# A change to a kernel

A Trainium2 kernel in Tile for eight cores. Each change is traced through the code before it is run; then its result is given, and at the end why.

## The inputs

From the reference program:

~~~python
kernel_name = 'mk_sandwich_d2_jaxref_r8_ad9cd8'
~~~

The reference program's inputs, by name, type and shape, before any split over the cores:

~~~text
L0_attn_x: bfloat16 [1, 2048, 128]
L0_attn_W_qkv: bfloat16 [128, 384]
L0_attn_b_qkv: bfloat16 [384]
L0_attn_W_proj: bfloat16 [128, 128]
L0_attn_b_proj: bfloat16 [128]
L0_ffn_wi: bfloat16 [512, 128]
L0_ffn_bi: bfloat16 [512]
L0_ffn_wo: bfloat16 [128, 512]
L0_ffn_bo: bfloat16 [128]
L0_ffn_lora_A: bfloat16 [8, 16, 128]
L0_ffn_lora_B: bfloat16 [8, 512, 16]
L0_ffn_gate_w: bfloat16 [8, 128]
L0_ffn_gate_b: bfloat16 [8]
L1_attn_Wq: bfloat16 [128, 1024]
L1_attn_Wkv: bfloat16 [128, 2048]
L1_attn_Wo: bfloat16 [1024, 128]
L1_attn_bo: bfloat16 [128]
L1_attn_pre_proj: bfloat16 [16, 16]
L1_attn_post_proj: bfloat16 [16, 16]
L1_attn_mem_k: bfloat16 [16, 16, 64]
L1_attn_mem_v: bfloat16 [16, 16, 64]
L1_ffn_ln_w: bfloat16 [128]
L1_ffn_ln_b: bfloat16 [128]
L1_ffn_router_w: bfloat16 [128, 8]
L1_ffn_gate_w: bfloat16 [8, 128, 256]
L1_ffn_up_w: bfloat16 [8, 128, 256]
L1_ffn_down_w: bfloat16 [8, 256, 128]
L1_ffn_sh_gate: bfloat16 [128, 256]
L1_ffn_sh_up: bfloat16 [128, 256]
L1_ffn_sh_down: bfloat16 [256, 128]
~~~

## The kernel

This version passes the check below. Parts that the changes do not touch are left out, as marked.

~~~python
import math
import ml_dtypes
import numpy as np
import concourse.bass as bass
from concourse import mybir
ALU = mybir.AluOpType
AF = mybir.ActivationFunctionType
AX = mybir.AxisListType
BF = mybir.dt.bfloat16
F16 = mybir.dt.float16
F32 = mybir.dt.float32
ALL = [list(range(8))]
STAGE = 9
NEG = -59904.0
TOPK = 64
PROBES = 6
def how(it, h, r):
    if it in (15, 11):
        return "act" if r > 0 else "dve"
    if it == 7:
        return "act" if 0 < r < 4 else "dve"
    return "dve"
def _norm_isf(p):
    lo, hi = -8.0, 8.0
    for _ in range(80):
        m = (lo + hi) / 2
        if 0.5 * math.erfc(m / math.sqrt(2)) > p:
            lo = m
        else:
            hi = m
    return (lo + hi) / 2
def _consts():
    bf = ml_dtypes.bfloat16
    ident = np.eye(128, dtype=np.float32)
    dmat = np.eye(128, dtype=np.float32)
    dmat[0, :] = -1.0
# ... lines 37 to 53 left out
    iota8 = np.tile(np.arange(8, dtype=np.float32), (128, 1))
    zt = np.zeros((128, 32), np.float32)
    gt = np.zeros((128, 32), np.float32)
    for it in range(16):
        for p in range(128):
            i = it * 128 + p
            q = min(max(58.0 / (i + 1), 1e-3), 0.97)
            z = _norm_isf(q)
            zt[p, 2 * it:2 * it + 2] = z + (0.07 if it < 7 else 0.03)
            gt[p, 2 * it:2 * it + 2] = 0.95 * q / (63.5 * math.exp(-z * z / 2) / math.sqrt(2 * math.pi))
    short = (np.arange(128) < 47).astype(np.float32)[:, None]
    cf = np.concatenate([ident, bmask, bmask16, iota8, zt, gt, short], 1).astype(np.float32)
    return ident.astype(bf), cb, cs, cf
def input_shard_spec():
    ax = ("core_a", "core_b", "hbm")
    return {
        "L0_attn_x": (None, ax, None),
        "L1_attn_pre_proj": (None, ax),
        "L1_attn_mem_v": (ax, None, None),
    }
def kernel(tc, ins, outs):
    nc = tc.nc
    v, s, g, te = nc.vector, nc.scalar, nc.gpsimd, nc.tensor
# ... lines 77 to 83 left out
    with ExitStack() as es:
# ... lines 85 to 88 left out
        eps = cst.tile([128, 2], F32, name="eps")
        g.memset(eps[:], 1e-5)
        elog = cst.tile([128, 2], F32, name="elog")
        g.memset(elog[:], math.e)
        ones_r = cst.tile([1, 128], BF, name="ones_r")
        g.memset(ones_r[:], 1.0)
        ones_c = cst.tile([128, 1], BF, name="ones_c")
        g.memset(ones_c[:], 1.0)
        s.preload_act_table_set("natural_log_exp_and_others")
        x_bf = act.tile([128, 2, 128], BF, name="x_bf")
        nc.sync.dma_start(out=x_bf[:], in_=ins["L0_attn_x"][0].rearrange("(t p) d -> p t d", p=128))
        ident = cst.tile([128, 128], BF, name="ident")
        nc.scalar.dma_start(out=ident[:], in_=ci_d[:, :])
        ident = ident[:]
        wqkv = wp.tile([128, 384], BF, name="wqkv")
        nc.sync.dma_start(out=wqkv[:], in_=ins["L0_attn_W_qkv"][:, :])
        cf = cst.tile([128, cf_np.shape[1]], F32, name="cf")
        nc.sync.dma_start(out=cf[:], in_=cf_d[:, :])
        rows = cst.tile([1, 128 * 4 + 384 + 8], BF, name="rows")
# ... lines 108 to 112 left out
        brow = cst.tile([7, 128], BF, name="brow")
# ... lines 114 to 117 left out
        cs = cst.tile([16, cs_np.shape[1]], BF, name="cs")
        nc.sync.dma_start(out=cs[:], in_=cs_d[:, :])
        cb = cst.tile([128, cb_np.shape[1]], BF, name="cb")
        nc.sync.dma_start(out=cb[:], in_=cb_d[:, :])
        dmat, negm, negT = cb[:, 0:128], cb[:, 128:256], cb[:, 256:384]
        sel, esel, msel = cs[:, 0:1024], cs[:, 1024:2048], cs[:, 2048:2112]
        identf, bmask, bmask16 = cf[:, 0:128], cf[:, 128:256], cf[:, 256:272]
        iota8, zt, gt, short = cf[:, 272:280], cf[:, 280:312], cf[:, 312:344], cf[:, 344:345]
        wi_n = wp.tile([128, 4, 128], BF, name="wi_n")
        nc.sync.dma_start(out=wi_n[:], in_=ins["L0_ffn_wi"].rearrange("(c p) d -> p c d", p=128))
        la_n = wp.tile([128, 128], BF, name="la_n")
        nc.sync.dma_start(out=la_n[:], in_=ins["L0_ffn_lora_A"].rearrange("e r d -> (e r) d"))
        gw_n = wp.tile([8, 128], BF, name="gw_n")
        nc.sync.dma_start(out=gw_n[:], in_=ins["L0_ffn_gate_w"][:, :])
        lb_n = wp.tile([128, 4, 8, 16], BF, name="lb_n")
        for e in range(8):
            nc.gpsimd.dma_start(out=lb_n[:, :, e, :], in_=ins["L0_ffn_lora_B"][e].rearrange("(c p) r -> p c r", p=128))
        wo_n = wp.tile([128, 512], BF, name="wo_n")
        nc.sync.dma_start(out=wo_n[:], in_=ins["L0_ffn_wo"][:, :])
        wq_n = wp.tile([128, 1024], BF, name="wq_n")
        nc.sync.dma_start(out=wq_n[:], in_=ins["L1_attn_Wq"][:, :])
        wk_n = wp.tile([128, 1024], BF, name="wk_n")
        nc.sync.dma_start(out=wk_n[:], in_=ins["L1_attn_Wkv"][:, 0:1024])
        pid = nc.sync.partition_id()
        wv_n = wp.tile([128, 128], BF, name="wv_n")
        nc.sync.dma_start(out=wv_n[:], in_=ins["L1_attn_Wkv"][:, bass.ds(pid * 128 + 1024, 128)])
        pre_n = wp.tile([16, 2], BF, name="pre_n")
        nc.sync.dma_start(out=pre_n[:], in_=ins["L1_attn_pre_proj"][:, :])
        mk_n = wp.tile([16, 16, 64], BF, name="mk_n")
        nc.sync.dma_start(out=mk_n[:], in_=ins["L1_attn_mem_k"].rearrange("h m d -> m h d"))
        mvx = wp.tile([32, 2, 65], BF, name="mvx")
# ... lines 149 to 151 left out
        wo1 = wp.tile([128, 8, 128], BF, name="wo1")
        nc.sync.dma_start(out=wo1[:], in_=ins["L1_attn_Wo"].rearrange("(c p) d -> p c d", p=128))
        rw = wp.tile([128, 8], BF, name="rw")
        nc.sync.dma_start(out=rw[:], in_=ins["L1_ffn_router_w"][:, :])
        gw = wp.tile([128, 9, 256], BF, name="gw")
        nc.sync.dma_start(out=gw[:, 0:8, :], in_=ins["L1_ffn_gate_w"].rearrange("e h i -> h e i"))
        nc.sync.dma_start(out=gw[:, 8, :], in_=ins["L1_ffn_sh_gate"][:, :])
        uw = wp.tile([128, 9, 256], BF, name="uw")
        nc.sync.dma_start(out=uw[:, 0:8, :], in_=ins["L1_ffn_up_w"].rearrange("e h i -> h e i"))
        nc.sync.dma_start(out=uw[:, 8, :], in_=ins["L1_ffn_sh_up"][:, :])
        dw = wp.tile([128, 9, 2, 128], BF, name="dw")
# ... lines 163 to 165 left out
        def ln_stats(src):
            st = sm.tile([128, 2, 6], F32, name="lnst")
            mv = sm.tile([128, 2, 2], F32, name="lnmv")
            rs = sm.tile([128, 2], F32, name="lnrs")
            for t in range(2):
                v.bn_stats(st[:, t, :], src[:, t, :])
            for t in range(2):
                v.bn_aggr(mv[:, t, :], st[:, t, :])
            s.activation(rs[:], mv[:, :, 1], AF.Ln, bias=eps[:, 0:1])
            s.activation(rs[:], rs[:], AF.Exp, scale=-0.5)
            return mv, rs
        def ln(dst, src):
            mv, rs = ln_stats(src)
            for t in range(2):
                v.tensor_scalar(dst[:, t, :], src[:, t, :], mv[:, t, 0:1], rs[:, t:t + 1], op0=ALU.subtract, op1=ALU.mult)
        def ln_add(dst, src, res, name):
            tmp = act.tile([128, 2, 128], F32, name=name)
            ln(tmp, src)
            v.tensor_tensor(dst[:], tmp[:], res[:], op=ALU.add)
        def allgather(dst, src):
            with tc.collective(replica_groups=ALL, shared_outs=[dst], sems=1) as cc:
                (recv,) = cc.sems
                inc = cc.remote_dma_broadcast_einops(dst, src, remote_sem=recv, repeat="R p f -> S p R f")
                cc.wait_inc(recv, inc, acquire=[dst])
        def dump(t3):
            act = es.enter_context(tc.sbuf_pool(name="dump", bufs=1))
            ob = act.tile([128, 2, 128], BF, name="dumpb")
            v.tensor_copy(ob[:], t3[:])
            oa = act.tile([128, 8, 256], BF, name="dumpa")
            allgather(oa[:], ob[:].rearrange("p t d -> p (t d)"))
            nc.sync.dma_start(
                out=out.rearrange("o (r t p) d -> p (o r) t d", r=8, p=128),
                in_=oa[:].rearrange("p r (t d) -> p r t d", t=2))
        bcol = cst.tile([128, 8], F32, name="bcol")
        wcol = bcol
        x1 = act.tile([128, 2, 128], F32, name="x1")
        x2 = act.tile([128, 2, 128], F32, name="x2")
        x3 = act.tile([128, 2, 128], F32, name="x3")
        h3T = act.tile([128, 384], BF, name="h3T")
        xT = act.tile([128, 8, 384], BF, name="xT")
        Gk = act.tile([128, 2, 128], BF, name="Gk")
        Mk = act.tile([128, 32], BF, name="Mk")
        wvt = act.tile([128, 128], BF, name="wvt")
        with tc.psum_pool(name="ps1", bufs=1) as ps:
            def trans(src3, name, dst=None):
                p = ps.tile([128, 2, 128], BF, name="trp", bufs=1)
                for t in range(2):
                    te.transpose(p[:, t, :], src3[:, t, :], ident)
                d = act.tile([128, 256], BF, name=name) if dst is None else dst
                s.activation(d[:] if dst is None else d, p[:].rearrange("p t d -> p (t d)"), AF.Copy)
                return d
            h1 = act.tile([128, 2, 128], BF, name="h1")
            ln(h1, x_bf)
            h1T = trans(h1, "h1T")
            bp = ps.tile([128, 8], BF, name="misc")
# ... lines 221 to 223 left out
            qp = ps.tile([128, 256], F32, name="pa")
            te.matmul(qp[:], lhsT=wqkv[:, 0:128], rhs=h1T[:], start=True, stop=True)
            kvp = ps.tile([128, 2, 256], F32, name="pb")
# ... lines 227 to 229 left out
            ke = act.tile([128, 2, 128], F32, name="ke")
            v.tensor_scalar(ke[:], kvp[:, :, 0:128], 0.0, None, op0=ALU.min)
            s.activation(ke[:], ke[:], AF.Exp)
            pk = act.tile([128, 2, 128], BF, name="pk")
            v.scalar_tensor_tensor(pk[:], kvp[:, :, 0:128], 1.0, ke[:], op0=ALU.add, op1=ALU.max)
            vx = act.tile([128, 2, 129], BF, name="vx")
            g.memset(vx[:, :, 128:129], 1.0)
            s.activation(vx[:, :, 0:128], kvp[:, :, 128:256], AF.Copy)
            kv = ps.tile([128, 129], F32, name="pc")
            for t in range(2):
                te.matmul(kv[:], lhsT=pk[:, t, :], rhs=vx[:, t, :], start=(t == 0), stop=(t == 1))
            kvm = act.tile([128, 128], F32, name="kvm")
            v.tensor_tensor(kvm[:], kv[:, 0:128], bmask, op=ALU.mult)
            kvc = act.tile([128, 9], F32, name="kvc")
            v.tensor_copy(kvc[:, 8:9], kv[:, 128:129])
            v.tensor_reduce(kvc[:, 0:8], kvm[:].rearrange("p (h m) -> p m h", m=8), axis=AX.X, op=ALU.add)
            kvg = act.tile([128, 8, 9], F32, name="kvg")
            allgather(kvg[:], kvc[:])
            sc = ps.tile([128, 8, 2], F32, name="misc")
            for c in range(8):
                te.matmul(sc[:, c, :], lhsT=sel[0:16, c * 128:(c + 1) * 128], rhs=pre_n[:], start=True, stop=True)
            scs = wp.tile([128, 8, 2], F32, name="scs")
            v.tensor_scalar(scs[:], sc[:], 0.125, None, op0=ALU.mult)
            sWq = wp.tile([128, 2, 8, 128], BF, name="sWq")
            WkT = wp.tile([128, 8, 128], BF, name="WkT")
            for hf in range(2):
                wq = ps.tile([128, 4, 128], F32, name="pi", bufs=2)
# ... lines 257 to 260 left out
                wk = ps.tile([128, 4, 128], F32, name="pi", bufs=2)
# ... lines 262 to 264 left out
            mkp = ps.tile([128, 8, 16], BF, name="wtp")
            for c in range(8):
                te.transpose(mkp[:, c, :], mk_n[:, 2 * c:2 * c + 2, :].rearrange("m h d -> m (h d)"), ident[0:16, 0:16])
            mkT = wp.tile([128, 8, 16], BF, name="mkT")
            v.tensor_copy(mkT[:], mkp[:])
            gp = ps.tile([128, 2, 128], F32, name="pb")
# ... lines 271 to 274 left out
            mp = ps.tile([128, 32], F32, name="misc")
# ... lines 276 to 279 left out
            wvp = ps.tile([128, 128], F32, name="pc")
            te.matmul(wvp[:], lhsT=dmat, rhs=wv_n[:], start=True, stop=True)
            v.tensor_copy(wvt[:], wvp[:])
            qm = act.tile([128, 256], F32, name="qm")
            v.tensor_scalar(qm[:], qp[:], bcol[:, 0:1], 0.0, op0=ALU.add, op1=ALU.min)
            s.activation(qm[:], qm[:], AF.Exp)
            pq = act.tile([128, 256], BF, name="pq")
            v.scalar_tensor_tensor(pq[:], qp[:], bcol[:, 7:8], qm[:], op0=ALU.add, op1=ALU.max)
            kvs = act.tile([128, 9], F32, name="kvs")
            v.tensor_reduce(kvs[:], kvg[:].rearrange("p r f -> p f r"), axis=AX.X, op=ALU.add)
            kvb = act.tile([128, 144], BF, name="kvb")
# ... lines 291 to 293 left out
            ap_ = ps.tile([128, 2, 144], F32, name="pa")
            for t in range(2):
                te.matmul(ap_[:, t, :], lhsT=pq[:, t * 128:(t + 1) * 128], rhs=kvb[:], start=True, stop=True)
            den = act.tile([128, 2, 16], F32, name="den")
            v.tensor_scalar(den[:], ap_[:, :, 128:144], 1e-6, None, op0=ALU.add)
            v.reciprocal(den[:], den[:])
            at = act.tile([128, 2, 128], F32, name="at")
# ... lines 301 to 307 left out
            h2 = act.tile([128, 2, 128], BF, name="h2")
            ln(h2, x1)
            h2T = trans(h2, "h2T")
            gwT = wp.tile([128, 8], BF, name="gwT")
            wtp = ps.tile([128, 4, 128], BF, name="wtp")
            te.transpose(wtp[:, 0, 0:8], gw_n[:], ident[0:8, 0:8])
            v.tensor_copy(gwT[:], wtp[:, 0, 0:8])
            laT = wp.tile([128, 128], BF, name="laT")
            wtp = ps.tile([128, 4, 128], BF, name="wtp")
            te.transpose(wtp[:, 0, :], la_n[:], ident)
            s.activation(laT[:], wtp[:, 0, :], AF.Copy)
            wiT = wp.tile([128, 4, 128], BF, name="wiT")
            lbT = wp.tile([128, 4, 128], BF, name="lbT")
            woT = wp.tile([128, 4, 128], BF, name="woT")
            for dst, src in ((wiT, lambda c: wi_n[:, c, :]), (lbT, lambda c: lb_n[:, c, :, :].rearrange("p e r -> p (e r)")),
                             (woT, lambda c: wo_n[:, c * 128:(c + 1) * 128])):
                wtp = ps.tile([128, 4, 128], BF, name="wtp")
# ... lines 325 to 327 left out
            lg = ps.tile([128, 2, 8], F32, name="misc")
# ... lines 329 to 331 left out
            hap = ps.tile([128, 2, 128], F32, name="pc")
            for t in range(2):
                te.matmul(hap[:, t, :], lhsT=h2T[:, t * 128:(t + 1) * 128], rhs=laT[:], start=True, stop=True)
            lgs = act.tile([128, 2, 8], F32, name="lgs")
            v.tensor_copy(lgs[:], lg[:])
            m8 = act.tile([128, 2, 8], F32, name="m8")
            i8 = act.tile([128, 2, 8], mybir.dt.uint32, name="i8")
            i8f = act.tile([128, 2, 8], F32, name="i8f")
            oh = act.tile([128, 2, 2, 8], F32, name="oh")
            ex = act.tile([128, 2, 8], F32, name="ex")
            nm = act.tile([128, 2], F32, name="nm")
            vs = act.tile([128, 2], F32, name="vs")
# ... lines 344 to 347 left out
            hAm = act.tile([128, 2, 2, 128], BF, name="hAm")
# ... lines 349 to 353 left out
            hAp = ps.tile([128, 2, 256], BF, name="pb")
# ... lines 355 to 357 left out
            hAT = act.tile([128, 2, 256], BF, name="hAT")
# ... lines 359 to 364 left out
            e2 = act.tile([128, 2], F32, name="e2")
            v.tensor_tensor(e2[:], ex[:, :, 0], ex[:, :, 1], op=ALU.add)
            v.tensor_tensor(vs[:], vs[:], e2[:], op=ALU.mult)
            rl = act.tile([128, 4, 2, 256], BF, name="rl")
            for c in range(4):
                ip = ps.tile([128, 2, 256], F32, name="pi", bufs=2)
# ... lines 371 to 373 left out
                if c % 2 == 0:
                    s.activation(rl[:, c, :, :], ip[:], AF.Relu, bias=bcol[:, 1 + c:2 + c])
                else:
                    v.tensor_scalar(rl[:, c, :, :], ip[:], bcol[:, 1 + c:2 + c], 0.0, op0=ALU.add, op1=ALU.max)
            two_r = act.tile([1, 128], BF, name="two_r")
            g.memset(two_r[:], 2.0)
            fp = ps.tile([128, 2, 128], F32, name="pa")
            for t in range(2):
                te.matmul(fp[:, t, :], lhsT=two_r[:], rhs=bo0_r, start=True, stop=False)
                for c in range(4):
                    for j in range(2):
                        te.matmul(fp[:, t, :], lhsT=rl[:, c, j, t * 128:(t + 1) * 128], rhs=woT[:, c, :], start=False, stop=(c == 3 and j == 1))
            fo = act.tile([128, 2, 128], F32, name="fo")
            for t in range(2):
                v.tensor_scalar(fo[:, t, :], fp[:, t, :], vs[:, t:t + 1], None, op0=ALU.mult)
            ln_add(x2, fo, x1, "lt2")
            if STAGE == 2:
                dump(x2)
                return
            h3 = act.tile([128, 2, 128], BF, name="h3")
            g.memset(h3[:, :, 0:1], 1.0)
            mv, rs = ln_stats(x2)
            for t in range(2):
                v.tensor_scalar(h3[:, t, 1:128], x2[:, t, 1:128], mv[:, t, 0:1], rs[:, t:t + 1], op0=ALU.subtract, op1=ALU.mult)
            trans(h3, "h3T", dst=h3T[:, 0:256])
            m2 = ps.tile([128, 128], F32, name="pc")
            for t in range(2):
                te.matmul(m2[:], lhsT=h3[:, t, :], rhs=h3[:, t, :], start=(t == 0), stop=(t == 1))
            v.tensor_scalar(h3T[:, 256:384], m2[:], 1.0 / 256, None, op0=ALU.mult)
            allgather(xT[:], h3T[:])
        def xs(a, b):
            r = a // 256
            return xT[:, r, a - 256 * r:b - 256 * r]
        def xs2(a, b):
            return xT[:, a // 256:b // 256, 0:256]
        Qt = act.tile([128, 2, 2048], F16, name="Qt")
        Vx = act.tile([128, 16, 2, 65], BF, name="Vx")
        g.memset(Vx[:, :, :, 64:65], 1.0)
        g.memset(mvx[0:16, 0, 64:65], 1.0)
        onesm = act.tile([32, 1], BF, name="onesm")
        g.memset(onesm[:], 1.0)
        nc.sync.dma_start(out=mvx[16:32, 1, 64:65], in_=onesm[16:32, :])
        t0, sg, gs, mu, T = [{gi: act.tile([128, 8 if gi > 1 else 16], F32, name=f"{nm}{gi}") for gi in (3, 2, 1)}
                             for nm in ("t0_", "sg", "gs", "mu", "T")]
        def part(d, gi):
            return d[gi][:] if gi > 1 else d[1][:, 8 * gi:8 * gi + 8]
        M2 = act.tile([128, 128], F16, name="M2")
        pre = es.enter_context(tc.sbuf_pool(name="pre", bufs=2))
        es2 = ExitStack()
        sp = es2.enter_context(tc.sbuf_pool(name="sp", bufs=1))
        mp_ = es2.enter_context(tc.sbuf_pool(name="mkp", bufs=2))
        ep = es2.enter_context(tc.sbuf_pool(name="ep", bufs=3))
        WT = [16 + 128 * (it + 1) for it in range(16)]
        S16 = {}
        for it in range(16):
            for h in range(2):
                S16[it, h] = sp.tile([128, WT[it]], F16, name=f"S{it}_{h}")
        oT = act.tile([128, 2048], BF, name="oT")
        with tc.psum_pool(name="ps3", bufs=1) as ps:
            def big(shape, dt=F32):
                return ps.tile(shape, dt, name="big", bufs=3)
            mp = big([128, 128])
            for r in range(8):
                te.matmul(mp[:], lhsT=ident, rhs=xT[:, r, 256:384], start=(r == 0), stop=(r == 7))
            v.tensor_scalar(M2[:], mp[:], 0.125, None, op0=ALU.mult)
            def guess(b):
                c0, c1 = 512 * b, 512 * b + 512
                p = big([128, 2, 512])
                for h in range(2):
                    te.matmul(p[:, h, :], lhsT=Gk[:, h, :], rhs=xs2(c0, c1), start=True, stop=True)
                s.activation(Qt[:, :, c0:c1], p[:], AF.Copy)
                p = big([128, 2, 512])
                for h in range(2):
                    te.matmul(p[:, h, :], lhsT=M2[:], rhs=Qt[:, h, c0:c1], start=True, stop=True)
                prod = pre.tile([128, 2, 512], BF, name="prod")
                v.tensor_tensor(prod[:], p[:], Qt[:, :, c0:c1], op=ALU.mult)
                st = ps.tile([128, 2, 8], F32, name="acc0", bufs=1)
                for q in range(4):
                    for h in range(2):
                        u = 2 * q + h
                        te.matmul(st[:, 0, u:u + 1], lhsT=Qt[:, h, c0 + q * 128:c0 + (q + 1) * 128], rhs=M2[:, 0:1], start=True, stop=True)
                        te.matmul(st[:, 1, u:u + 1], lhsT=prod[:, h, q * 128:(q + 1) * 128], rhs=ones_c[:], start=True, stop=True)
                f = slice(8 * b, 8 * b + 8)
                mu_, sg_, t0_, T_, gs_ = [part(d, b) for d in (mu, sg, t0, T, gs)]
                v.tensor_copy(mu_, st[:, 0, :])
                v.tensor_tensor(sg_, mu_, mu_, op=ALU.mult)
                v.tensor_tensor(sg_, st[:, 1, :], sg_, op=ALU.subtract)
                v.tensor_scalar(sg_, sg_, 1e-20, None, op0=ALU.max)
                s.activation(sg_, sg_, AF.Ln)
                s.activation(sg_, sg_, AF.Exp, scale=0.5)
                v.tensor_tensor(t0_, sg_, zt[:, f], op=ALU.mult)
                v.tensor_tensor(T_, t0_, mu_, op=ALU.add)
                g.tensor_tensor(t0_, t0_, mu_, op=ALU.add)
                g.tensor_tensor(gs_, sg_, gt[:, f], op=ALU.mult)
            def values(q):
                p = big([128, 4, 2, 64])
                for t in range(4):
                    a = (q * 4 + t) * 128
                    te.matmul(p[:, t, :, :], lhsT=xs(a, a + 128), rhs=wvt[:], start=True, stop=True)
                s.activation(Vx[:, q * 4:q * 4 + 4, :, 0:64], p[:], AF.Copy)
            def scores(it, h):
                n = 128 * (it + 1)
                lq = Qt[:, h, it * 128:(it + 1) * 128]
                for c0 in range(0, n, 1024):
                    cw = min(1024, n - c0)
                    p = big([128, 1024])
                    for b0 in range(0, cw, 512):
                        bw = min(512, cw - b0)
                        last = c0 + b0 + bw == n
                        if last:
                            te.matmul(p[:, b0 + bw - 128:b0 + bw], lhsT=ident, rhs=negm, start=True, stop=False, skip_group_check=True)
                        k0 = c0 + b0
                        for k in range(k0, k0 + bw, 256) if bw % 256 else [None]:
                            if k is None:
                                te.matmul(p[:, b0:b0 + bw], lhsT=lq, rhs=xs2(k0, k0 + bw), start=not last, stop=True, skip_group_check=True)
                            else:
                                kw = min(256, k0 + bw - k)
                                te.matmul(p[:, b0 + k - k0:b0 + k - k0 + kw], lhsT=lq, rhs=xs(k, k + kw),
                                          start=not last, stop=True, skip_group_check=True)
                    ew = cw
                    if c0 + cw == n and cw < 1024:
                        te.matmul(p[:, cw:cw + 16], lhsT=xs(it * 128, it * 128 + 128), rhs=Mk[:, h * 16:h * 16 + 16],
                                  start=(cw % 512 == 0), stop=True, skip_group_check=True)
                        ew = cw + 16
                    s.activation(S16[it, h][:, c0:c0 + ew], p[:, 0:ew], AF.Copy)
                if n % 1024 == 0:
                    p = big([128, 16])
                    te.matmul(p[:], lhsT=xs(it * 128, it * 128 + 128), rhs=Mk[:, h * 16:h * 16 + 16], start=True, stop=True)
                    s.activation(S16[it, h][:, n:n + 16], p[:], AF.Copy)
            junk = act.tile([128, 2064], F16, name="junk")
            junka = act.tile([128, 2064], F16, name="junka")
            def exact_rows(h):
                S = S16[0, h]
                mm = sm.tile([128, 8], F32, name="xm")
                w2 = sm.tile([128, 144], F16, name="xw")
                src = S
                for r in range(8):
                    v.max(mm[:], src[:])
                    if r < 7:
                        v.match_replace(w2[:], mm[:], src[:], NEG)
                        src = w2
                mn = sm.tile([128, 144], F32, name="xmn")
                v.tensor_scalar(mn[:], S[:], -30000.0, 60000.0 * 2, op0=ALU.is_lt, op1=ALU.mult)
                v.tensor_tensor(mn[:], mn[:], S[:], op=ALU.add)
                lo = sm.tile([128, 1], F32, name="xlo")
                v.tensor_reduce(lo[:], mn[:], axis=AX.X, op=ALU.min)
                v.tensor_tensor(lo[:], lo[:], mm[:, 7:8], op=ALU.max)
                sl = sm.tile([128, 1], F32, name="xsl")
                v.tensor_scalar(sl[:], sg[1][:, h:h + 1], 0.002, None, op0=ALU.mult)
                v.tensor_tensor(T[1][:, h:h + 1], lo[:], sl[:], op=ALU.subtract)
            def search(b):
                lo_it, n = (4 * b, 8) if b > 1 else (0, 16)
                its = [it for it in range(lo_it + n // 2 - 1, lo_it - 1, -1) if it > 0]
                Tb = T[b]
                cp = act.tile([128, 2, n], F32, name=f"cp{b}")
                L = act.tile([128, 2, n], F32, name=f"L{b}")
                tp = act.tile([128, 2, n], F32, name=f"tp{b}")
                m = act.tile([128, 2, n], F32, name=f"m{b}")
                d = act.tile([128, n], F32, name=f"d{b}")
                w = act.tile([128, n], F32, name=f"w{b}")
                g.memset(L[:], -64.0)
                g.memset(tp[:], 0.0)
                if b == 1:
                    g.memset(cp[:], float(TOPK))
                cnt = cp[:, 0, :]
                for r in range(PROBES):
                    fp_, fq = None, []
                    for it in its:
                        W = WT[it]
                        for h in range(2):
                            q = 2 * (it - lo_it) + h
                            way = how(it, h, r)
                            if way == "act":
                                s.activation(junka[:, 0:W], S16[it, h][:], AF.Sign, bias=Tb[:, q:q + 1], scale=-1.0, accum_out=cp[:, 0, q:q + 1])
                            elif way == "dve":
                                v.tensor_scalar(junk[:, 0:W], S16[it, h][:], Tb[:, q:q + 1], None, op0=ALU.is_ge, op1=ALU.add,
                                                accum_out=cp[:, 0, q:q + 1])
                            else:
                                mk = mp_.tile([128, 1824], BF, name="mk")
                                v.tensor_scalar(mk[:, 0:W], S16[it, h][:], Tb[:, q:q + 1], None, op0=ALU.is_ge)
                                if fp_ is None:
                                    fp_ = ps.tile([128, 4, 128], F32, name=f"acc{b % 2}", bufs=1)
                                k = q - 2 * (min(i for i in its if how(i, 0, r) == "fold") - lo_it)
                                for c in range(0, W, 128):
                                    cw = min(128, W - c)
                                    te.matmul(fp_[:, k, 0:cw], lhsT=ident, rhs=mk[:, c:c + cw], start=(not fq and c == 0), stop=(c + 128 >= W),
                                              skip_group_check=True)
                                fq.append(q)
                    if fq:
                        v.tensor_reduce(cp[:, 0, min(fq):min(fq) + 4], fp_[:], axis=AX.X, op=ALU.add)
                    for it in its:
                        if how(it, 0, r) == "act":
                            q0 = 2 * (it - lo_it)
                            g.tensor_scalar(cp[:, 0, q0:q0 + 2], cp[:, 0, q0:q0 + 2], -0.5, WT[it] / 2, op0=ALU.mult, op1=ALU.add)
                    g.tensor_scalar(cp[:, 1, :], cnt, -1.0, 2.0 * TOPK, op0=ALU.mult, op1=ALU.add)
                    g.tensor_scalar(m[:], cp[:], TOPK - 0.25, 1.0, op0=ALU.is_ge, op1=ALU.mult)
                    u = sm.tile([128, 2, n], F32, name=f"u{b}")
                    g.tensor_tensor(u[:], tp[:], L[:], op=ALU.subtract)
                    g.tensor_tensor(u[:], u[:], m[:], op=ALU.mult)
                    g.tensor_tensor(L[:], L[:], u[:], op=ALU.add)
                    g.tensor_tensor(w[:], L[:, 0, :], L[:, 1, :], op=ALU.add)
                    g.tensor_scalar(w[:], w[:], -0.4, 2.0, op0=ALU.mult, op1=ALU.min)
                    g.tensor_tensor(m[:], L[:], w[:].unsqueeze(1).to_broadcast([128, 2, n]), op=ALU.add)
                    g.tensor_tensor(d[:], tp[:, 0, :], cnt, op=ALU.add)
                    g.tensor_tensor(d[:], d[:], m[:, 0, :], op=ALU.subtract)
                    g.tensor_scalar(d[:], d[:], -float(TOPK), 0.0, op0=ALU.add, op1=ALU.max)
                    g.tensor_tensor(d[:], d[:], m[:, 0, :], op=ALU.add)
                    g.tensor_tensor(w[:], d[:], m[:, 1, :], op=ALU.add)
                    g.tensor_scalar(w[:], w[:], 0.0, 1.0, op0=ALU.max, op1=ALU.mult)
                    g.tensor_tensor(tp[:, 0, :], d[:], w[:], op=ALU.subtract)
                    g.tensor_tensor(d[:], tp[:, 0, :], gs[b][:], op=ALU.mult)
                    g.tensor_tensor(Tb[:], d[:], t0[b][:], op=ALU.add)
                    if r < PROBES - 1:
                        g.tensor_scalar(tp[:, 1, :], tp[:, 0, :], -1.0, 0.0, op0=ALU.mult, op1=ALU.add)
                    yield
                if b == 1:
                    exact_rows(0)
                    exact_rows(1)
            def attend(gi):
                i0 = gi * 512
                tp = ps.tile([8, 128], F32, name="big", bufs=3)
                te.transpose(tp[:], part(T, gi), identf)
                tr = sm.tile([8, 128], F16, name="tr")
                s.activation(tr[:], tp[:], AF.Copy, scale=-1.0)
                for h in range(2):
                    nc.sync.dma_start(out=Qt[0:1, h, i0:i0 + 512], in_=tr[h::2, :])
                yield
                accs = [None, None]
                started = [False, False]
                for h in range(2):
                    accs[h] = ps.tile([128, 4, 65], F32, name=f"acc{h}", bufs=1)
                def av(h, lhs, it, rhs, last):
                    te.matmul(accs[h][:, it - 4 * gi, :], lhsT=lhs, rhs=rhs, start=not started[h], stop=last, skip_group_check=True)
                    started[h] = True
                def post(p, np_, n):
                    E = ep.tile([128, 1024], F16, name="E")
                    s.activation(E[0:np_, 0:n], p, AF.Exp)
                    A = ep.tile([128, 1024], F16, name="A")
                    v.tensor_scalar(A[0:np_, 0:n], E[0:np_, 0:n], 1.0, None, op0=ALU.max)
                    B = ep.tile([128, 1024], F16, name="B")
                    v.tensor_scalar(B[0:np_, 0:n], E[0:np_, 0:n], 1.0, 1.0, op0=ALU.is_ge, op1=ALU.subtract)
                    return A, B
                p = ps.tile([128, 1024], F32, name="big", bufs=3)
                te.matmul(p[0:32, 0:512], lhsT=Mk[:], rhs=xs2(i0, i0 + 512), start=True, stop=False)
                for h in range(2):
                    te.matmul(p[0:32, 0:512], lhsT=msel[0:1, 32 * h:32 * h + 32], rhs=Qt[0:1, h, i0:i0 + 512], start=False, stop=(h == 1))
                A, B = post(p[0:32, 0:512], 32, 512)
                for h in range(2):
                    for X in (A, B):
                        for it in range(4 * gi, 4 * gi + 4):
                            av(h, X[0:32, (it - 4 * gi) * 128:(it - 4 * gi + 1) * 128], it, mvx[:, h, :], False)
                for h in range(2):
                    segs = [[(2 * a, 0, 512), (2 * a + 1, 512, 512)] for a in range(2 * gi)]
                    b = 4 * gi
                    segs.append([(b, 0, 512), (b + 1, 512, 384), (b + 3, 896, 128)])
                    segs.append([(b + 2, 0, 256)])
                    for unit in segs:
                        p = ps.tile([128, 1024], F32, name="big", bufs=3)
                        n = 0
                        for jb, o, w in unit:
                            diag = jb >= b
                            if diag:
                                te.matmul(p[:, o:o + 128], lhsT=ident, rhs=negT, start=True, stop=False, skip_group_check=True)
                            te.matmul(p[:, o:o + w], lhsT=xs(jb * 128, (jb + 1) * 128), rhs=Qt[:, h, i0 + 512 - w:i0 + 512],
                                      start=not diag, stop=True, skip_group_check=True)
                            n = max(n, o + w)
                        A, B = post(p[:, 0:n], 128, n)
                        for jb, o, w in unit:
                            for X in (A, B):
                                for q in range(w // 128):
                                    it = 4 * gi + 4 - w // 128 + q
                                    last = X is B and jb == max(it if it < b + 3 else b + 2, b if it == b else 0)
                                    av(h, X[:, o + q * 128:o + (q + 1) * 128], it, Vx[:, jb, h, :], last)
                        yield
                ob = ep.tile([128, 4, 128], BF, name="ob")
                for h in range(2):
                    rc = sm.tile([128, 4], F32, name="rc")
                    v.reciprocal(rc[:], accs[h][:, :, 64])
                    v.tensor_tensor(ob[:, :, h * 64:h * 64 + 64], accs[h][:, :, 0:64], rc[:].unsqueeze(2).to_broadcast([128, 4, 64]), op=ALU.mult)
                op_ = ps.tile([128, 4, 128], BF, name="big", bufs=3)
                for q in range(4):
                    te.transpose(op_[:, q, :], ob[:, q, :], ident)
                s.activation(oT[:, i0:i0 + 512], op_[:].rearrange("p q f -> p (q f)"), AF.Copy)
            def emit_scores(gi):
                for it in range(4 * gi + 3, 4 * gi - 1, -1):
                    for h in range(2):
                        scores(it, h)
            def step(gen, n=1):
                for _ in range(n):
                    next(gen, None)
            def drain(gen):
                for _ in gen:
                    pass
            guess(3)
            for h in range(2):
                scores(15, h)
            guess(2)
            for it in range(14, 7, -1):
                for h in range(2):
                    scores(it, h)
            guess(1)
            guess(0)
            s3, s2, s1 = [search(b) for b in (3, 2, 1)]
            for r in range(PROBES):
                step(s3)
                if r == 1:
                    emit_scores(1)
                    emit_scores(0)
                    for q in range(4):
                        values(q)
                step(s2)
                if r > 3:
                    step(s1)
            drain(s3)
            drain(s2)
            a3, a2, a1, a0 = [attend(gi) for gi in (3, 2, 1, 0)]
            step(a3)
            step(s1)
            step(a3, 3)
            step(a2)
            for r in range(PROBES):
                step(s1)
                step(a3, 4)
            drain(a3)
            step(a2, 8)
            step(a1)
            drain(a2)
            step(a0)
            drain(a1)
            drain(a0)
        es2.close()
        act = es.enter_context(tc.sbuf_pool(name="late", bufs=1))
        oG = act.tile([128, 8, 256], BF, name="oG")
        with tc.collective(replica_groups=ALL, shared_outs=[oG[:]], sems=1) as cc:
# ... lines 708 to 710 left out
        with tc.psum_pool(name="ps4", bufs=1) as ps:
            def trans(src3, name):
                p = ps.tile([128, 2, 128], BF, name="trp", bufs=1)
                for t in range(2):
                    te.transpose(p[:, t, :], src3[:, t, :], ident)
                return p
            yp = ps.tile([128, 2, 128], F32, name="pa")
            for t in range(2):
                te.matmul(yp[:, t, :], lhsT=ones_r[:], rhs=bo1_r, start=True, stop=False)
                for r in range(8):
                    te.matmul(yp[:, t, :], lhsT=oG[:, r, t * 128:(t + 1) * 128], rhs=wo1[:, r, :], start=False, stop=(r == 7))
            ln_add(x3, yp, x2, "lt3")
            if STAGE == 3:
                dump(x3)
                return
            h4 = act.tile([128, 2, 128], F32, name="h4")
            ln(h4, x3)
            h5 = act.tile([128, 2, 128], BF, name="h5")
            ln(h5, h4)
            xp = trans(h5, "h5T")
            xf = act.tile([128, 256], BF, name="xf")
            v.tensor_scalar(xf[:], xp[:].rearrange("p t d -> p (t d)"), bcol[:, 5:6], bcol[:, 6:7], op0=ALU.mult, op1=ALU.add)
            lg = ps.tile([128, 2, 8], F32, name="misc")
            for t in range(2):
                te.matmul(lg[:, t, :], lhsT=xf[:, t * 128:(t + 1) * 128], rhs=rw[:], start=True, stop=True)
            lgs = act.tile([128, 2, 8], F32, name="lgs2")
            v.tensor_copy(lgs[:], lg[:])
            m8 = act.tile([128, 2, 8], F32, name="m8b")
            i8 = act.tile([128, 2, 8], mybir.dt.uint32, name="i8b")
            i8f = act.tile([128, 2, 8], F32, name="i8fb")
            wm = act.tile([128, 2, 8], BF, name="wm")
            ts_ = act.tile([128, 2], F32, name="tsc")
# ... lines 743 to 745 left out
            v.tensor_copy(i8f[:], i8[:])
            v.tensor_scalar(ts_[:], m8[:, :, 0], -1.0, 80.0, op0=ALU.mult, op1=ALU.min)
            g.tensor_tensor(ts_[:], elog[:], ts_[:], op=ALU.pow)
            v.tensor_scalar(ts_[:], ts_[:], 1.0, None, op0=ALU.add)
# ... lines 750 to 752 left out
            wmp = ps.tile([8, 256], BF, name="misc")
            for t in range(2):
                te.transpose(wmp[:, t * 128:(t + 1) * 128], wm[:, t, :], ident)
            wmT = act.tile([8, 256], BF, name="wmT")
            v.tensor_copy(wmT[:], wmp[:])
            xe = act.tile([128, 9, 256], BF, name="xe")
            for e2_ in range(4):
                bp2 = ps.tile([128, 2, 256], F32, name="pb", bufs=2)
# ... lines 761 to 764 left out
            hm = act.tile([128, 9, 2, 256], BF, name="hm")
            fp = ps.tile([128, 2, 128], F32, name="pa")
            for e in [8] + list(range(8)):
                src = xf[:] if e == 8 else xe[:, e, :]
                gpp = ps.tile([128, 2, 256], F32, name="pg", bufs=2)
                for c in range(2):
                    te.matmul(gpp[:, c, :], lhsT=gw[:, e, c * 128:(c + 1) * 128], rhs=src, start=True, stop=True)
                upp = ps.tile([128, 2, 256], F32, name="pb", bufs=2)
                for c in range(2):
                    te.matmul(upp[:, c, :], lhsT=uw[:, e, c * 128:(c + 1) * 128], rhs=src, start=True, stop=True)
                sl = sm.tile([128, 2, 256], BF, name="sl")
# ... lines 776 to 781 left out
            r4 = act.tile([128, 2, 128], F32, name="r4")
            v.tensor_tensor(r4[:], fp[:], h4[:], op=ALU.add)
            x4 = act.tile([128, 2, 128], F32, name="x4")
# ... lines 785 to 787 left out
~~~

## The check

Each version is built for the chip and then run in the instruction-level simulator with its race detector on. The run must end, and the outputs must be finite and agree with the reference within bounds. A version can fail by a data race, a semaphore race, a deadlock, NaN or inf, wrong values, a read of memory that it has not written, or a refusal by the build. The simulator fills memory that was never written with NaN and refuses most reads of bytes that still belong to an earlier tile. Tile gives a tile its slot at its first write; tiles of one tag take their slots in the order in which the code first writes them, while other ready work may be reordered; a deadlock over slots is found when the kernel is built. The race detector takes semaphore waits and drains, with what follows from them, as order. Queue order serves between TensorE's matmuls and transposes, except in the row-tile case below; on another engine it does not order a compute instruction's write after an earlier compute instruction's read, whatever the distance. It also counts as data races, when nothing orders them, two engines on one PSUM bank and 32-partition quadrant, reads included; two matmuls from different row tiles of one tiling mode into one bank and quadrant; and two Pool instructions in which different Q7 cores both read or both write the same 16 partitions, the cores being counted from each operand's start partition. A wait on an engine's compute instruction covers its earlier compute instructions. Most reads of SBUF or PSUM bytes last written under another tensor's name are refused, padding included.

## Change 1, to the kernel above

~~~diff
--- before.py
+++ after.py
@@ -14,12 +14,8 @@
 NEG = -59904.0
 TOPK = 64
 PROBES = 6
-def how(it, h, r):
-    if it in (15, 11):
-        return "act" if r > 0 else "dve"
-    if it == 7:
-        return "act" if 0 < r < 4 else "dve"
-    return "dve"
+def on_act(it, r):
+    return r > 1 and it in (15, 13, 11, 7)
 def _norm_isf(p):
     lo, hi = -8.0, 8.0
     for _ in range(80):
@@ -415,13 +411,13 @@
         nc.sync.dma_start(out=mvx[16:32, 1, 64:65], in_=onesm[16:32, :])
         t0, sg, gs, mu, T = [{gi: act.tile([128, 8 if gi > 1 else 16], F32, name=f"{nm}{gi}") for gi in (3, 2, 1)}
                              for nm in ("t0_", "sg", "gs", "mu", "T")]
+        ri, nb = [{gi: act.tile([128, 8 if gi > 1 else 16], F32, name=f"{nm}{gi}") for gi in (3, 2, 1)} for nm in ("ri", "nb")]
         def part(d, gi):
             return d[gi][:] if gi > 1 else d[1][:, 8 * gi:8 * gi + 8]
         M2 = act.tile([128, 128], F16, name="M2")
         pre = es.enter_context(tc.sbuf_pool(name="pre", bufs=2))
         es2 = ExitStack()
         sp = es2.enter_context(tc.sbuf_pool(name="sp", bufs=1))
-        mp_ = es2.enter_context(tc.sbuf_pool(name="mkp", bufs=2))
         ep = es2.enter_context(tc.sbuf_pool(name="ep", bufs=3))
         WT = [16 + 128 * (it + 1) for it in range(16)]
         S16 = {}
@@ -454,23 +450,30 @@
                         te.matmul(st[:, 0, u:u + 1], lhsT=Qt[:, h, c0 + q * 128:c0 + (q + 1) * 128], rhs=M2[:, 0:1], start=True, stop=True)
                         te.matmul(st[:, 1, u:u + 1], lhsT=prod[:, h, q * 128:(q + 1) * 128], rhs=ones_c[:], start=True, stop=True)
                 f = slice(8 * b, 8 * b + 8)
-                mu_, sg_, t0_, T_, gs_ = [part(d, b) for d in (mu, sg, t0, T, gs)]
+                mu_, sg_, t0_, gs_, ri_, nb_ = [part(d, b) for d in (mu, sg, t0, gs, ri, nb)]
                 v.tensor_copy(mu_, st[:, 0, :])
                 v.tensor_tensor(sg_, mu_, mu_, op=ALU.mult)
                 v.tensor_tensor(sg_, st[:, 1, :], sg_, op=ALU.subtract)
                 v.tensor_scalar(sg_, sg_, 1e-20, None, op0=ALU.max)
                 s.activation(sg_, sg_, AF.Ln)
                 s.activation(sg_, sg_, AF.Exp, scale=0.5)
+                v.tensor_tensor(gs_, sg_, gt[:, f], op=ALU.mult)
                 v.tensor_tensor(t0_, sg_, zt[:, f], op=ALU.mult)
-                v.tensor_tensor(T_, t0_, mu_, op=ALU.add)
-                g.tensor_tensor(t0_, t0_, mu_, op=ALU.add)
-                g.tensor_tensor(gs_, sg_, gt[:, f], op=ALU.mult)
+                v.reciprocal(ri_, gs_)
+                v.tensor_tensor(t0_, t0_, mu_, op=ALU.add)
+                v.scalar_tensor_tensor(nb_, t0_, -1.0, ri_, op0=ALU.mult, op1=ALU.mult)
             def values(q):
                 p = big([128, 4, 2, 64])
                 for t in range(4):
                     a = (q * 4 + t) * 128
                     te.matmul(p[:, t, :, :], lhsT=xs(a, a + 128), rhs=wvt[:], start=True, stop=True)
                 s.activation(Vx[:, q * 4:q * 4 + 4, :, 0:64], p[:], AF.Copy)
+            def evac(dst, src, it, h):
+                if it == 0:
+                    s.activation(dst, src, AF.Copy)
+                else:
+                    u = 2 * (it % 4) + h
+                    s.activation(dst, src, AF.Identity, scale=part(ri, it // 4)[:, u:u + 1], bias=part(nb, it // 4)[:, u:u + 1])
             def scores(it, h):
                 n = 128 * (it + 1)
                 lq = Qt[:, h, it * 128:(it + 1) * 128]
@@ -495,11 +498,11 @@
                         te.matmul(p[:, cw:cw + 16], lhsT=xs(it * 128, it * 128 + 128), rhs=Mk[:, h * 16:h * 16 + 16],
                                   start=(cw % 512 == 0), stop=True, skip_group_check=True)
                         ew = cw + 16
-                    s.activation(S16[it, h][:, c0:c0 + ew], p[:, 0:ew], AF.Copy)
+                    evac(S16[it, h][:, c0:c0 + ew], p[:, 0:ew], it, h)
                 if n % 1024 == 0:
                     p = big([128, 16])
                     te.matmul(p[:], lhsT=xs(it * 128, it * 128 + 128), rhs=Mk[:, h * 16:h * 16 + 16], start=True, stop=True)
-                    s.activation(S16[it, h][:, n:n + 16], p[:], AF.Copy)
+                    evac(S16[it, h][:, n:n + 16], p[:], it, h)
             junk = act.tile([128, 2064], F16, name="junk")
             junka = act.tile([128, 2064], F16, name="junka")
             def exact_rows(h):
@@ -524,7 +527,6 @@
             def search(b):
                 lo_it, n = (4 * b, 8) if b > 1 else (0, 16)
                 its = [it for it in range(lo_it + n // 2 - 1, lo_it - 1, -1) if it > 0]
-                Tb = T[b]
                 cp = act.tile([128, 2, n], F32, name=f"cp{b}")
                 L = act.tile([128, 2, n], F32, name=f"L{b}")
                 tp = act.tile([128, 2, n], F32, name=f"tp{b}")
@@ -537,55 +539,40 @@
                     g.memset(cp[:], float(TOPK))
                 cnt = cp[:, 0, :]
                 for r in range(PROBES):
-                    fp_, fq = None, []
                     for it in its:
                         W = WT[it]
                         for h in range(2):
                             q = 2 * (it - lo_it) + h
-                            way = how(it, h, r)
-                            if way == "act":
-                                s.activation(junka[:, 0:W], S16[it, h][:], AF.Sign, bias=Tb[:, q:q + 1], scale=-1.0, accum_out=cp[:, 0, q:q + 1])
-                            elif way == "dve":
-                                v.tensor_scalar(junk[:, 0:W], S16[it, h][:], Tb[:, q:q + 1], None, op0=ALU.is_ge, op1=ALU.add,
+                            if on_act(it, r):
+                                s.activation(junka[:, 0:W], S16[it, h][:], AF.Sign, bias=tp[:, 0, q:q + 1], scale=-1.0, accum_out=cp[:, 0, q:q + 1])
+                            else:
+                                v.tensor_scalar(junk[:, 0:W], S16[it, h][:], tp[:, 0, q:q + 1], None, op0=ALU.is_ge, op1=ALU.add,
                                                 accum_out=cp[:, 0, q:q + 1])
-                            else:
-                                mk = mp_.tile([128, 1824], BF, name="mk")
-                                v.tensor_scalar(mk[:, 0:W], S16[it, h][:], Tb[:, q:q + 1], None, op0=ALU.is_ge)
-                                if fp_ is None:
-                                    fp_ = ps.tile([128, 4, 128], F32, name=f"acc{b % 2}", bufs=1)
-                                k = q - 2 * (min(i for i in its if how(i, 0, r) == "fold") - lo_it)
-                                for c in range(0, W, 128):
-                                    cw = min(128, W - c)
-                                    te.matmul(fp_[:, k, 0:cw], lhsT=ident, rhs=mk[:, c:c + cw], start=(not fq and c == 0), stop=(c + 128 >= W),
-                                              skip_group_check=True)
-                                fq.append(q)
-                    if fq:
-                        v.tensor_reduce(cp[:, 0, min(fq):min(fq) + 4], fp_[:], axis=AX.X, op=ALU.add)
                     for it in its:
-                        if how(it, 0, r) == "act":
+                        if on_act(it, r):
                             q0 = 2 * (it - lo_it)
                             g.tensor_scalar(cp[:, 0, q0:q0 + 2], cp[:, 0, q0:q0 + 2], -0.5, WT[it] / 2, op0=ALU.mult, op1=ALU.add)
-                    g.tensor_scalar(cp[:, 1, :], cnt, -1.0, 2.0 * TOPK, op0=ALU.mult, op1=ALU.add)
-                    g.tensor_scalar(m[:], cp[:], TOPK - 0.25, 1.0, op0=ALU.is_ge, op1=ALU.mult)
                     u = sm.tile([128, 2, n], F32, name=f"u{b}")
                     g.tensor_tensor(u[:], tp[:], L[:], op=ALU.subtract)
+                    g.tensor_scalar(m[:, 0, :], cnt, TOPK - 0.25, 1.0, op0=ALU.is_ge, op1=ALU.mult)
+                    g.tensor_scalar(m[:, 1, :], cnt, TOPK + 0.25, 1.0, op0=ALU.is_le, op1=ALU.mult)
                     g.tensor_tensor(u[:], u[:], m[:], op=ALU.mult)
+                    g.tensor_tensor(d[:], tp[:, 0, :], cnt, op=ALU.add)
                     g.tensor_tensor(L[:], L[:], u[:], op=ALU.add)
                     g.tensor_tensor(w[:], L[:, 0, :], L[:, 1, :], op=ALU.add)
                     g.tensor_scalar(w[:], w[:], -0.4, 2.0, op0=ALU.mult, op1=ALU.min)
                     g.tensor_tensor(m[:], L[:], w[:].unsqueeze(1).to_broadcast([128, 2, n]), op=ALU.add)
-                    g.tensor_tensor(d[:], tp[:, 0, :], cnt, op=ALU.add)
                     g.tensor_tensor(d[:], d[:], m[:, 0, :], op=ALU.subtract)
                     g.tensor_scalar(d[:], d[:], -float(TOPK), 0.0, op0=ALU.add, op1=ALU.max)
                     g.tensor_tensor(d[:], d[:], m[:, 0, :], op=ALU.add)
                     g.tensor_tensor(w[:], d[:], m[:, 1, :], op=ALU.add)
                     g.tensor_scalar(w[:], w[:], 0.0, 1.0, op0=ALU.max, op1=ALU.mult)
                     g.tensor_tensor(tp[:, 0, :], d[:], w[:], op=ALU.subtract)
-                    g.tensor_tensor(d[:], tp[:, 0, :], gs[b][:], op=ALU.mult)
-                    g.tensor_tensor(Tb[:], d[:], t0[b][:], op=ALU.add)
                     if r < PROBES - 1:
                         g.tensor_scalar(tp[:, 1, :], tp[:, 0, :], -1.0, 0.0, op0=ALU.mult, op1=ALU.add)
                     yield
+                g.tensor_tensor(d[:], tp[:, 0, :], gs[b][:], op=ALU.mult)
+                g.tensor_tensor(T[b][:], d[:], t0[b][:], op=ALU.add)
                 if b == 1:
                     exact_rows(0)
                     exact_rows(1)
@@ -673,34 +660,25 @@
                     scores(it, h)
             guess(1)
             guess(0)
+            for it in range(7, -1, -1):
+                for h in range(2):
+                    scores(it, h)
             s3, s2, s1 = [search(b) for b in (3, 2, 1)]
+            step(s3)
+            step(s2)
             for r in range(PROBES):
                 step(s3)
-                if r == 1:
-                    emit_scores(1)
-                    emit_scores(0)
-                    for q in range(4):
-                        values(q)
+                step(s1)
                 step(s2)
-                if r > 3:
-                    step(s1)
-            drain(s3)
-            drain(s2)
+            for q in range(4):
+                values(q)
+            drain(s1)
             a3, a2, a1, a0 = [attend(gi) for gi in (3, 2, 1, 0)]
-            step(a3)
-            step(s1)
-            step(a3, 3)
-            step(a2)
-            for r in range(PROBES):
-                step(s1)
-                step(a3, 4)
-            drain(a3)
-            step(a2, 8)
-            step(a1)
-            drain(a2)
-            step(a0)
-            drain(a1)
-            drain(a0)
+            for a, b in ((a3, a2), (a2, a1), (a1, a0), (a0, None)):
+                step(a, 4)
+                if b is not None:
+                    step(b)
+                drain(a)
         es2.close()
         act = es.enter_context(tc.sbuf_pool(name="late", bufs=1))
         oG = act.tile([128, 8, 256], BF, name="oG")
~~~

### Trace

1. Hunks in order.
 - a) `how` goes and `on_act(it, r)` arrives: the Sign path for it in (15, 13, 11, 7) when r > 1.
 - b) New SBUF dictionaries `ri`, `nb`: F32, 8 or 16 columns per group. Pool `mkp` is removed.
 - c) `guess` stops writing `T`. It writes `gs_`, `ri_`, `t0_`, `nb_`, all on VectorE.
 - d) `evac` replaces the Copy from "big" to `S16`. For it > 0 it uses Identity with per-partition scale and bias.
 - e) `search` probes against `tp[:, 0, q:q+1]`. The fold branch and `Tb` go, `cp[:, 1, :]` is no longer written, `m` is built in two halves, and `T` is written after the loop.
 - f) The driver issues scores 7..0 before the searches, with new `step` counts, and finishes the searches before `attend`.

2. Hunk a, count conversion. Sign with scale -1 and bias tp gives sign(tp - S), summed to below - above. Then `-0.5, WT[it] / 2` gives W/2 - (below - above)/2 = the count above. For it = 15, W = 2064. On r = 0 and 1 no tile takes this path. The correction loop uses the same `on_act(it, r)`, so each column is corrected exactly when it was written by Sign. Closed.

3. Hunk b, names and space. `ri` and `nb` add 2 × (32 + 32 + 64) = 256 bytes per partition, while `mkp` frees 2 × 3648 bytes. `mp_` was read only in the removed fold branch. The space question closes.

4. Hunk c, first writers. `guess(3)` writes columns 0..7 of `ri[3]` and `nb[3]`. `guess(1)` writes `d[1][:, 8:16]` and `guess(0)` writes `d[1][:, 0:8]`. The driver calls `guess(3)` before `scores(15, h)`, `guess(2)` before 14..8, and `guess(1)` and `guess(0)` before 7..0. `evac` reads u = 2*(it % 4)+h of group it // 4, which matches u = 2*q + h in `guess`: for it = 13, h = 1, u = 3 of group 3. Written before read, same names. VectorE takes at most one PSUM tensor here (`st`), and the reciprocal chain is all SBUF. Tile orders the same-engine read-after-writes. Closed.

5. Algebra. Is the normalised search the same search? S' = S·ri + nb = (S - t0)/gs. The old test S >= tp·gs + t0 equals S' >= tp, given gs > 0. gs is positive because `sg_` is floored before Ln and `gt` is positive. At r = 0, tp = 0, matching the old first `T` = t0. Closed for finite entries.

6. Hunk d, legality. Scale and bias are `[128,1]` F32 SBUF operands, which the Trainium skill's ScalarE page allows for an ACTIVATE with a PSUM input. Cheap functions sit in every table set, with copy and identity named. Legal.

7. Hunk d, range. What happens to masked entries? `scores` first puts `te.matmul(p[:, b0 + bw - 128:b0 + bw], lhsT=ident, rhs=negm, start=True, ...)` into the diagonal block, then adds the scores. The fill of `negm` lies in `_consts`, partly left out. `exact_rows` still bounds it: it detects masked entries by `-30000.0 ... ALU.is_lt` and adds 120000, and `NEG = -59904.0`. The masks are therefore below -30000, and presumably NEG. F16 reaches about -65504, so the old Copy stored them finite.

8. Size of `ri` from the printed constants. `gt` = 0.95·q/(63.5·phi(z)).
 - For it = 15, p = 127: q = 58/2048 = 0.0283, z about 1.91, phi about 0.065, gt about 0.0066.
 - For it = 1, p = 0: q = 58/129 = 0.45, z about 0.13, phi about 0.396, gt about 0.017.
 - A mask of -59904 stays in F16 only if gs >= 59904/65504 = 0.914, so sg >= 54 for it = 1 and sg >= 138 for it = 15. Even with -30000, gs >= 0.46 is needed, so sg >= 27 for it = 1.

9. Can sg be that large? `attend` stores `s.activation(E[0:np_, 0:n], p, AF.Exp)` in F16, where p is score minus T. That stays finite only while score - T is below about 11. With 2048 keys and a threshold near z = 1.9, the largest scores lie about 1.5 to 2 sg above T. So sg is only a few units in the kernel that passes. With sg = 3 and it = 15, gs is about 0.02, ri about 50 and the mask about -3·10^6. Stored to `S16`, an F16 tile, this is beyond range and converts to -inf unless the write clamps. The Trainium skill does not say that ScalarE clamps on an F16 write.

10. Would the -inf harm the counts? `is_ge` against a finite tp gives 0, and Sign of +inf gives 1, so counts stay right. `exact_rows` reads only `S16[0, h]`, which still uses Copy. The -inf therefore does not reach the outputs, but it is written on the way, in every diagonal tile with it > 0. The first is `scores(15, 0)`, second chunk, right after `guess(3)`.

11. Hunk e, remaining reads. `m[:, 1, :]` with cnt <= TOPK + 0.25 equals the old 128 - cnt >= 63.75. `cp[:, 1, :]` has no remaining reader. For b = 1, columns 0 and 1 hold the 64 from memset; their T is overwritten by `exact_rows`. Moving `d` = tp + cnt earlier is safe, since nothing between writes `d`, `tp[:, 0]` or `cnt`. Closed.

12. Hunk f. `s3` and `s2` get 1 + 6 = 7 resumes: six yields, then the tail that writes `T`. `s1` gets 6 resumes plus `drain`. All of `T` is written before `part(T, gi)` is read. In `attend`, `step(b)` runs only the transpose part before `drain(a)`, so the next group's "acc0"/"acc1" follow the last reads of the current ones. "big" keeps 3 buffers of two banks, plus two acc banks: eight. No slot cycle appears, and Tile makes the waits.

13. Weighing. Build, ordering, slots and algebra close. The one fault is the F16 overflow of masked scores at `evac`, met in the first scored tile and independent of schedule. It counts as inf on the way, although the outputs would probably agree if such an intermediate or a clamping write were tolerated. That tolerance is the remaining doubt. The forecast is an inf at the Identity write into `S16[15, 0]`.

Verdict before the run: it produces NaN or inf (chance of passing: 32 in 100).

### Result

The version produced NaN or inf.

~~~text
concourse.bass_interp.WorkerFailure: Worker process crashed during simulation: 1 (exit code 1), 2 (exit code 1), 3 (exit code 1), 4 (exit code 1), 5 (exit code 1), 6 (exit code 1), 7 (exit code 1), 8 (exit code 1)
Worker 1 raised bass_rust.NonfiniteError: S15_0_616 has 8128 nonfinite elements, 3.076550387596899%
(The other workers' errors are in this exception's `raised`, and on stderr.)
~~~

## Trying a fix

Steps 7 to 10 found it: `S15_0` holds 8128 = 128·127/2 nonfinite elements, the strict upper triangle of one diagonal block. Masked scores need a per-row floor before `ri` scales them in every diagonal block with it > 0, whatever `negm` holds; `exact_rows` keeps raw scores.

~~~diff
--- before.py
+++ after.py
@@ -412,5 +412,5 @@
         t0, sg, gs, mu, T = [{gi: act.tile([128, 8 if gi > 1 else 16], F32, name=f"{nm}{gi}") for gi in (3, 2, 1)}
                              for nm in ("t0_", "sg", "gs", "mu", "T")]
-        ri, nb = [{gi: act.tile([128, 8 if gi > 1 else 16], F32, name=f"{nm}{gi}") for gi in (3, 2, 1)} for nm in ("ri", "nb")]
+        ri, nb, flo = [{gi: act.tile([128, 8 if gi > 1 else 16], F32, name=f"{nm}{gi}") for gi in (3, 2, 1)} for nm in ("ri", "nb", "flo")]
         def part(d, gi):
             return d[gi][:] if gi > 1 else d[1][:, 8 * gi:8 * gi + 8]
@@ -463,4 +463,5 @@
                 v.tensor_tensor(t0_, t0_, mu_, op=ALU.add)
                 v.scalar_tensor_tensor(nb_, t0_, -1.0, ri_, op0=ALU.mult, op1=ALU.mult)
+                v.scalar_tensor_tensor(part(flo, b), gs_, -60000.0, t0_, op0=ALU.mult, op1=ALU.add)
             def values(q):
                 p = big([128, 4, 2, 64])
@@ -499,4 +500,7 @@
                                   start=(cw % 512 == 0), stop=True, skip_group_check=True)
                         ew = cw + 16
+                    if it > 0 and c0 + cw == n:
+                        u = 2 * (it % 4) + h
+                        v.tensor_scalar(p[:, cw - 128:cw], p[:, cw - 128:cw], part(flo, it // 4)[:, u:u + 1], None, op0=ALU.max)
                     evac(S16[it, h][:, c0:c0 + ew], p[:, 0:ew], it, h)
                 if n % 1024 == 0:
~~~

The floor t0 - 60000·gs maps to about -60000 under `ri` and `nb`: finite in F16 and far below any plausible `tp`, so counts stay as traced. `flo` adds 128 bytes per partition. VectorE now writes F32 into `big` between the matmuls and the ScalarE read; Tile orders these accesses to the one tile. The remaining risk is a second fault in the reordered driver or the values, hidden by the early stop; steps 11 and 12 found none. Chance of passing: 80 in 100.

The patched version passed the check.

The run confirms that a floor on the 128 diagonal columns keeps `S16` finite, and that the reordered driver passes; the patched version was not run on a chip. It cures the fault and keeps the change. It gives up a direct evacuation: ScalarE now waits for a VectorE pass over each diagonal block. "need a per-row floor" is too strong: a smaller mask for it > 0 could also do.

## Why change 1 failed

F16 ends at 65504, and in the simulator a finite value beyond that range becomes nonfinite in the write; its check refused the nonfinite elements. An additive mask that is placed before a per-row scale is scaled with the scores. Before the change, `AF.Copy` stored the mask unscaled, and that alone protected these lines.

On a chip only the checker objects: for it > 0 these entries are read only by `search`, where -inf fails `is_ge` against a finite threshold, and should give the same Sign as any far-below score (not run).

The trace in hindsight. Steps 7 to 10 decided it. Three details are wrong, none of which bears on the verdict. Step 1 says that `cp[:, 1, :]` is no longer written, but for b = 1 `g.memset(cp[:], float(TOPK))` still fills it. Step 3 says that `mkp` frees 2 × 3648 bytes, but the old `how` never returned "fold", so `mk` was never made and nothing was freed; the 256 new bytes fitted all the same, since the run reached the simulator. Step 8's own figures give `gt` of about 0.0065 for it = 15, not 0.0066. Step 7 rested on the left-out fill of `negm` ("presumably NEG"), and step 9 guessed at the size of sg from the exponentials in `attend`. The result settles step 9's doubt: the F16 write did not clamp in the simulator. Step 10 named the tile rightly. Its claim for every other diagonal tile with it > 0, and step 13's that outputs would probably agree with the -inf in place, were not run. The patched version's pass bears out steps 11 and 12 in the simulator: with the masked entries finite, no second fault appeared in the search or the driver.

To carry over. When a change moves a per-row scale into the evacuation of scores that already hold an additive mask, multiply the mask by the largest scale and compare it with the range of the destination dtype.
